# A change to a kernel

A Trainium2 kernel in raw Bass. Each change is traced through the code before it is run; then its result is given, and at the end why.

## The inputs

From the reference program:

~~~python
kernel_name = 'mk_gnn_preln_d2_gnn_r32_623a99'
~~~

The reference program's inputs, by name, type and shape:

~~~text
x: float32 [3125, 64]
src: int32 [103125]
dst: int32 [103125]
edge_attr_64: float32 [103125, 64]
edge_weight: float32 [103125]
L0_gnn_We1: float32 [192, 64]
L0_gnn_be1: float32 [64]
L0_gnn_We2: float32 [64, 64]
L0_gnn_be2: float32 [64]
L0_gnn_We3: float32 [64, 64]
L0_gnn_be3: float32 [64]
L0_gnn_Wn1: float32 [128, 64]
L0_gnn_bn1: float32 [64]
L0_gnn_Wn2: float32 [64, 64]
L0_gnn_bn2: float32 [64]
L0_gnn_Wn3: float32 [64, 64]
L0_gnn_bn3: float32 [64]
L1_gnn_var_u: float32 [64, 8]
L1_gnn_var_c: float32 [8]
L1_gnn_var_w: float32 [8, 64, 64]
L1_gnn_var_b: float32 [64]
~~~

## The kernel

This version passes the check below. Parts that the changes do not touch are left out, as marked.

~~~python
from contextlib import ExitStack
import concourse.bass as bass
from concourse import mybir
F32 = mybir.dt.float32
I32 = mybir.dt.int32
BF16 = mybir.dt.bfloat16
ALU = mybir.AluOpType
ACT = mybir.ActivationFunctionType
AX_X = mybir.AxisListType.X
N = 3125
E = 103125
D = 64
M = 8
P = 125
NB = N // P
NT = E // P
TG = 3
NG = NT // TG
GE = TG * P
PAIRS = NG // 2
TRASH = N
LANES = 128
ROWS = N + 2 * P
IC = 75
NIC = NT // IC
DC = D + 1
ZC = M * D
RB = 4
TURNS = NG // RB
WG = 16
WM = WG * M
PARTS = 3
WP = WG * PARTS
# ... lines 34 to 38 left out
NOC = -(-NB // OB)
EPS = 1e-5
KEY = 4096.0
# ... lines 42 to 49 stand in the diff
    return c * CW, min(N, c * CW + CW)
def out_blocks(c):
    return c * OB, min(NB, c * OB + OB)
def build_gnn(nc, a, out):
    tA = nc.dram_tensor("table_src", (N, D), F32, kind="Internal").ap()
    tB = nc.dram_tensor("table_dst", (N, D), F32, kind="Internal").ap()
    tU = nc.dram_tensor("table_logit_src", (N, M), F32, kind="Internal").ap()
    tB3 = nc.dram_tensor("table_dst_parts", (N * PARTS, D), BF16, kind="Internal").ap()
    tU3 = nc.dram_tensor("table_logit_src_parts", (N * PARTS, M), BF16, kind="Internal").ap()
    tV = nc.dram_tensor("table_logit_dst", (N, M), F32, kind="Internal").ap()
    tZ = nc.dram_tensor("table_value_dst", (N * M, D), F32, kind="Internal").ap()
    tZrow = tZ.rearrange("(n m) f -> n (m f)", m=M)
# ... lines 62 to 68 stand in the diff
        def sb(name, shape, dt=F32):
            return ctx.enter_context(nc.sbuf_tensor(name, shape, dt))
        def sem(name):
            return ctx.enter_context(nc.semaphore(name))
        bank = [ctx.enter_context(nc.psum_tensor(f"bank{k}", [128, 512], F32)) for k in range(8)]
# ... lines 74 to 86 left out
        w_u = sb("w_u", [DC, 2 * M])
        vb = sb("vb", [P, D])
        eps_col = sb("eps_col", [P, 1])
# ... lines 90 to 96 stand in the diff
        dst_f = sb("dst_f", [P, NT])
        wgt = sb("wgt", [P, NT])
        key_back = sb("key_back", [P, NT])
        base_g = sb("base_g", [P, NG])
        base_p = sb("base_p", [WP, NG])
        rel_g = sb("rel_g", [P, NT])
        first_of = sb("first_of", [1, NG], I32)
        span = sb("span", [P, 4])
        flag = sb("flag", [1, 8])
        flag_i = sb("flag_i", [1, 2], I32)
# ... lines 107 to 113 stand in the diff
        h = sb("h", [P, NB, D])
        hv = sb("hv", [P, NB, HV])
        st = sb("st", [P, 4, NB])
# ... lines 117 to 122 left out
        sq = ab[:, :, 0:D]
        yT = sT[0:D, :]
        smf = sm[:].rearrange("p q b f -> p (q b f)")
# ... lines 126 to 133 stand in the diff
        H1 = sb("H1", [DC, RB, GE])
        H2 = sb("H2", [P, RB, TG, DC])
        KBT = sb("KBT", [WP, RB, GE], I32)
        OT = sb("OT", [WP, RB, GE], BF16)
        BW = sb("BW", [WP, RB, D], BF16)
        OE = sb("OE", [P, RB, TG, WG])
        slot_s = sb("slot_s", [LANES, RB, TG], I32)
        G = sb("G", [LANES, RB, TG, HW])
        UW = sb("UW", [WP, RB, M], BF16)
        EQW = sb("EQW", [P, TG, 2, LL])
        found = sb("found", [P, NT, 2])
        Q = sb("Q", [P, 2, TG, M, WG])
        R = sb("R", [DC, M, RB, WG])
        L = sb("L", [P, RB, TG, M])
        EX = sb("EX", [P, RB, TG, M])
# ... lines 149 to 161 stand in the diff
        zrow = ab[:].rearrange("p b f -> p (b f)")[:, 0:2 * ZC].rearrange("p (j f) -> p j f", j=2)
        Zf = Z[:].rearrange("p j q f -> p (j q f)")
        zero = Zf[:, 0:(NB + 1) * DC].rearrange("p (b f) -> p b f", f=DC)
        key_w = Zf[0:IC, 0:2 * NIC * P].rearrange("p (c e t) -> p c e t", e=P, t=2)
        key_raw = hv[0:IC].rearrange("p b f -> p (b f)")[:, 0:NIC * P].rearrange("p (c e) -> p c e", e=P)
        b_parts = G[0:P].rearrange("p j q f -> p (j q f)").bitcast(BF16)[:, 0:NB * PARTS * D].rearrange(
# ... lines 168 to 173 stand in the diff
        const_ready = sem("const_ready")
        pool_memset = sem("pool_memset")
        dve_step = sem("dve_step")
# ... lines 177 to 192 left out
        sp_go = sem("sp_go")
        sum_dve, sum_pe, sum_act = sem("sum_dve"), sem("sum_pe"), sem("sum_act")
        sum1_dve = sem("sum1_dve")
        sT_ready = sem("sT_ready")
        flag_ready = sem("flag_ready")
        proof_ready = sem("proof_ready")
# ... lines 199 to 205 stand in the diff
        u_out, v_out, hv_out = sem("u_out"), sem("v_out"), sem("hv_out")
        b_split, b_out, u_split = sem("b_split"), sem("b_out"), sem("u_split")
        proof_dve, proof_pe = sem("proof_dve"), sem("proof_pe")
        x_load = [sem(f"x_load{j}") for j in range(RB)]
        kbt_load = [[sem(f"kbt_load{l}_{j}") for j in range(RB)] for l in range(2)]
# ... lines 211 to 218 stand in the diff
        u_Q, u_agg, u_R, u_y, u_acc = (sem(f"u_{n}") for n in ("Q", "agg", "R", "y", "acc"))
        slots_ready = [sem(f"slots_ready{l}") for l in range(2)]
        slots_g = sem("slots_g")
# ... lines 222 to 273 left out
        DEPTH = 6
        DEPTH1 = 2 * RB + 1
        def over_groups(eng, body, depth=DEPTH):
            for s in range(2 * RB):
                body(s // RB, s % RB)
            with eng.Fori(2, TURNS) as t:
                for j in range(RB):
                    body(t, j)
            for s in range(TURNS * RB, NG + depth):
                body(s // RB, s % RB)
        def back(step, t, j, k):
            jk = (j - k) % RB
            tk = t + (j - k - jk) // RB
            if not isinstance(t, int) or 0 <= RB * tk + jk < NG:
                step(tk, jk)
        def done(eng, counter, t, j, k=0):
            g = RB * t + j - k
            if not isinstance(t, int) or g >= 0:
                eng.wait_ge(counter, g + 1)
# ... lines 293 to 308 left out
        def _(sp):
            sp.dma_start(rawi[:, 0], a["src"].rearrange("(c q p) -> q c p", q=IC, p=P)).then_inc(idx_in, 16)
            sp.dma_start(rawi[:, 1], a["dst"].rearrange("(c q p) -> q c p", q=IC, p=P)).then_inc(idx_in, 16)
            sp.dma_start(raw[:, 2], a["edge_weight"].rearrange("(c q p) -> q c p", q=IC, p=P)).then_inc(idx_in, 16)
# ... lines 313 to 335 left out
            with sp.If(flag_):
                def rows0w(t, j):
                    g = RB * t + j
                    done(sp, f_T, t, j, RB)
                    sp.dma_start(X[0:P, j, :, 0:D], edge_in[bass.ds(g * GE, GE), :].rearrange("(q p) f -> p q f", p=P)
                                 ).then_inc(x_load[j], 16)
                    done(sp, f_OT, t, j, RB)
# ... lines 343 to 348 stand in the diff
                    sp.dma_start(BW[:, j, :], tB3[bass.ds(first * PARTS, WP), :]).then_inc(bw_load[j], 16)
                sp.wait_ge(b_split, PARTS)
# ... lines 351 to 356 stand in the diff
                sp.wait_ge(zero_ready[0], 1)
                for q in range(TG):
                    sp.dma_start(sum0[q][0:N + P].rearrange(nodes, p=P), zero).then_inc(zero_out[0], 16)
                def rows0(i, j):
# ... lines 361 to 363 left out
                    sp.dma_start(X[0:P, j, :, 0:D], edge_in[bass.ds(g * GE, GE), :].rearrange("(q p) f -> p q f", p=P)
# ... lines 365 to 371 left out
                for q in range(TG):
                    sp.wait_ge(scat[0][q], 16 * NG)
# ... lines 374 to 384 left out
            def rows1w(t, j):
                g = RB * t + j
                done(sp, u_OT, t, j, RB)
                sp.sem_inc(sp_go, 1)
# ... lines 389 to 391 left out
                sp.sem_inc(sp_go, 1)
                first = sp.value_load(first_of[0:1, bass.ds(g, 1)], min_val=0, max_val=N - WG)
                sp.dma_start(UW[:, j, :], tU3[bass.ds(first * PARTS, WP), :]).then_inc(uw_load[j], 16)
# ... lines 395 to 399 left out
            with sp.Else():
# ... lines 401 to 417 left out
                for q in range(TG):
                    sp.wait_ge(scat[1][q], 16 * NG)
# ... lines 420 to 427 left out
        def _(pool):
# ... lines 429 to 452 left out
            def gathers0w(t, j):
                done(pool, slots_ready[0], t, j)
                pool.sem_inc(pool_go, 1)
# ... lines 456 to 459 left out
            def gathers1w(t, j):
                done(pool, slots_ready[1], t, j)
                pool.sem_inc(pool_go, 1)
# ... lines 463 to 466 left out
            def gathers(l, i, j):
                g = 2 * i + j
                pool.wait_ge((slots_ready[0], slots_g)[l], g + 1)
                pool.sem_inc(pool_go, 1)
# ... lines 471 to 483 left out
            def scatters(l, i, j):
                g = 2 * i + j
                for q in range(TG):
                    pool.wait_ge(scat[l][q], 16 * g)
                    pool.sem_inc(retired[l], 1)
                pool.wait_ge(dve_g[l], g * (DVE0, DVE1)[l] + (D0_C, D1_C)[l] + 2 * (DVE0, DVE1)[l])
                pool.sem_inc(pool_go, 1)
# ... lines 491 to 507 left out
            with pool.Else():
                pool.wait_ge(keys_out, 64)
# ... lines 510 to 514 left out
            pool.wait_ge(keys_out, 64)
# ... lines 516 to 526 left out
            with pool.If(proof_):
                pool.sem_inc(pool_go, 1)
# ... lines 529 to 537 left out
        def _(act):
# ... lines 539 to 542 left out
            def slots(l, i, j):
                g = 2 * i + j
                act.copy(slot_s[0:P, j, :], src_i[:, bass.ds(g * TG, TG)])
                act.copy(slot_d[:, j, :], dst_i[:, bass.ds(g * TG, TG)]).then_inc((slots_ready[0], slots_g)[l], 1)
            norm_std("", 0, NB)
            for c in range(NCH):
                lo, hi = chunk_cols(c)
                done_pe(act, ("hT", c))
                act.copy(hT[0:D, lo:hi], bank[c % 2][0:D, 0:hi - lo]).then_inc(act_step, 1)
# ... lines 552 to 557 left out
            act.copy(XT[0:D, 0, 0:DC], bank[5][0:D, 0:DC]).then_inc(act_step, 1)
            done_pe(act, "w3n")
            act.copy(w3[:], bank[6][0:DC, 0:D]).then_inc(act_step, 1)
            def group0(i, j):
                g = 2 * i + j
                act.wait_ge(pe_g[0], (g + 2) * PE0 + P0_T)
                act.copy(XT[:, j, :], bank[j % 2][:, 0:GE]).then_inc(act_g[0], 1)
                slots(0, i + 1, j)
                act.wait_ge(pe_g[0], (g + 2) * PE0 + P0_H1)
                act.activation(H1[0:D, j, :], bank[2 + j % 2][0:D, 0:GE], ACT.Relu).then_inc(act_g[0], 1)
                act.wait_ge(pe_g[0], (g + 2) * PE0 + P0_H2)
                act.activation(H2[:, j, :, 0:D], bank[4 + j % 2][0:P, 0:TG * D].rearrange("p (q f) -> p q f", q=TG),
# ... lines 570 to 572 left out
            act.sem_inc(act_g[0], 2 * ACT0)
            act.sem_inc(act_g[1], 2 * ACT1)
# ... lines 575 to 587 stand in the diff
                done(act, f_T, t, j)
                done(act, f_h1, t, j, RB)
                act.copy(XT[:, j, :], bank[j % 2][:, 0:GE]).then_inc(f_XT, 1)
                slots_w(0, t + 1, j)
            def hidden1_w(t, j):
                done(act, f_h1, t, j)
                done(act, f_h2, t, j, RB)
                act.activation(H1[0:D, j, :], bank[2 + j % 2][0:D, 0:GE], ACT.Relu).then_inc(f_H1, 1)
            def hidden2_w(t, j):
                done(act, f_h2, t, j)
                done(act, f_seg, t, j, RB)
                act.activation(H2[:, j, :, 0:D], bank[4 + j % 2][0:P, 0:TG * D].rearrange("p (q f) -> p q f", q=TG),
                               ACT.Relu).then_inc(f_H2, 1)
            def body0w(t, j):
# ... lines 602 to 612 stand in the diff
                    slots_w(0, 0, j)
                edge_keys()
                over_groups(act, body0w)
            with act.Else():
# ... lines 617 to 619 left out
                with act.Fori(0, PAIRS) as i:
# ... lines 621 to 623 left out
                for c in range(NCH):
                    lo, hi = chunk_cols(c)
                    act.wait_ge(sum_pe, c + 1)
                    act.copy(sT[:, lo:hi], bank[c % 2][0:DC, 0:hi - lo]).then_inc(sum_act, 1)
                act.wait_ge(sum_act, NCH)
                act.sem_inc(sT_ready, 1)
# ... lines 630 to 638 left out
            for half, chunks in HALVES:
                norm_std(half, *blocks_in(chunks))
                for c in chunks:
                    lo, hi = chunk_cols(c)
                    done_pe(act, ("h'T", c))
                    act.copy(hT[0:D, lo:hi], bank[c % 2][0:D, 0:hi - lo]).then_inc(act_step, 1)
# ... lines 645 to 666 left out
            with act.If(proof_):
                act.sem_inc(slots_g, 1)
            with act.Else():
                for b in range(NB):
# ... lines 671 to 673 left out
                    act.copy(zrow[:, b % 2, :], bank[2 + b % 2][0:P, :]).then_inc(z_act, 1)
# ... lines 675 to 681 left out
        def _(dve):
# ... lines 683 to 685 left out
            def win(ins):
                windows[0] += 1
                ins.then_inc(win_dve, 1)
                dve.wait_ge(win_dve, windows[0])
            def layer_norm(t, b0, b1, to):
# ... lines 691 to 696 left out
                step(dve.tensor_tensor(sqs, hs, hs, ALU.mult))
                done_dve(dve, ("sq", t))
                step(dve.tensor_reduce(st[:, 1, b0:b1], sqs, AX_X, ALU.add))
                done_act(dve, ("std", t))
                step(dve.reciprocal(st[:, 3, b0:b1], st[:, 2, b0:b1]))
                done_dve(dve, ("rstd", t))
                step(dve.tensor_tensor(hs, hs, st[:, 3, b0:b1].unsqueeze(2).to_broadcast([P, b1 - b0, D]), ALU.mult))
                done_dve(dve, ("norm", t))
# ... lines 705 to 710 stand in the diff
            step(dve.tensor_copy(raw[:, 0:2], rawi))
            done_dve(dve, "rawf")
            dve.wait_ge(x_in, 16)
            layer_norm("", 0, NB, h[:])
            dve.wait_ge(weights_in, 16 * WL)
            step(dve.tensor_scalar(w_u[0:D, 0:M], w_u[0:D, M:2 * M], -1.0, None, ALU.mult))
# ... lines 717 to 739 left out
            win(dve.tensor_reduce(span[:, 0:1], rel_g[:], AX_X, ALU.max))
            win(dve.tensor_reduce(span[:, 1:2], rel_g[:], AX_X, ALU.min))
            win(dve.tensor_scalar(span[:, 2:3], span[:, 0:1], float(1 - WG), None, ALU.add))
            win(dve.tensor_scalar(span[:, 3:4], span[:, 1:2], -1.0, None, ALU.mult))
            WIN_SPAN.append(windows[0] + 1)
            win(dve.tensor_reduce(span[:, 0:1], span[:, 2:4], AX_X, ALU.max))
            dve.wait_ge(win_pe, 2)
            win(dve.tensor_reduce(flag[:, 0:1], bank[4][0:1, 0:P], AX_X, ALU.max))
            win(dve.tensor_scalar(flag[:, 1:2], flag[:, 0:1], 0.0, None, ALU.is_le))
# ... lines 749 to 754 stand in the diff
            dve.sem_inc(dve_g[1], 2 * DVE1)
            dve.wait_ge(const_ready, CONSTS)
            def equal_rows(l, i, j, keys):
                g = 2 * i + j
                base, s = (g + 2) * (DVE0, DVE1)[l], dve_g[l]
                kf = keys[:, bass.ds(g * TG, TG)]
                dve.wait_ge(rows_in[l][j], (i + 1) * (32, 16)[l])
                dve.wait_ge(pe_g[l], (g + 1) * (PE0, PE1)[l])
                dve.tensor_tensor(S[:, j], KB[:, j, :].rearrange("p (q f) -> p q f", q=TG),
                                  kf.unsqueeze(2).to_broadcast([P, TG, P]), ALU.is_equal).then_inc(s, 1)
                dve.wait_ge(s, base + D0_S)
                dve.tensor_tensor(SL[:], S[:, j], tri[:].unsqueeze(1).to_broadcast([P, TG, P]),
                                  ALU.mult).then_inc(s, 1)
                dve.wait_ge(s, base + D0_SL)
                dve.tensor_reduce(dd[:, 0], SL[:], AX_X, ALU.add).then_inc(s, 1)
                dve.wait_ge(s, base + D0_CNT)
                dve.tensor_scalar(dd[:, 1], dd[:, 0], 1.0, None, ALU.min).then_inc(s, 1)
                dve.tensor_scalar(dd[:, 2], kf, -1.0, trash[:, 0:1], ALU.mult, ALU.add).then_inc(s, 1)
                dve.wait_ge(s, base + D0_OFF)
                dve.tensor_tensor(dd[:, 3], dd[:, 1], dd[:, 2], ALU.mult).then_inc(s, 1)
# ... lines 775 to 777 left out
            def group0(i, j):
# ... lines 779 to 783 left out
                dve.tensor_tensor(X[0:P, j, :, D:2 * D], X[0:P, j, :, D:2 * D], Y[:, j], ALU.add).then_inc(dve_g[0], 1)
# ... lines 785 to 787 left out
            def window_t(l, t, j):
                dve.wait_ge(kbt_load[l][j], (t + 1) * 16)
                done(dve, (f_h1, u_U)[l], t, j, RB)
                dve.tensor_scalar(OT[:, j, :], KBT[:, j, :], base_p[:, bass.ds(RB * t + j, 1)], None,
                                  ALU.is_equal).then_inc((f_OT, u_OT)[l], 1)
            def window_e(t, j):
                done(dve, f_seg, t, j, RB)
                dve.tensor_tensor(OE[:, j], iota_g[:].unsqueeze(1).to_broadcast([P, TG, WG]),
                                  rel_g[:, bass.ds((RB * t + j) * TG, TG)].unsqueeze(2).to_broadcast([P, TG, WG]),
                                  ALU.is_equal).then_inc(f_OE, 1)
            def add_window(t, j):
                done(dve, f_seg, t, j)
                done(dve, f_acc, t, j, 1)
# ... lines 801 to 818 stand in the diff
                of_b = ab[:, :, D:2 * D]
                done_act(dve, ("ab", NCH - 1))
                for k in range(PARTS):
                    dve.tensor_copy(b_parts[:, :, k, :], of_b).then_inc(b_split, 1)
# ... lines 823 to 836 stand in the diff
                with dve.Fori(0, PAIRS) as i:
                    group0(i, 0)
                    group0(i, 1)
# ... lines 840 to 845 left out
            def on_deg(ins):
                degs[0] += 1
                ins.then_inc(deg_dve, 1)
                dve.wait_ge(deg_dve, degs[0])
            dve.wait_ge(deg_pe, 1)
            on_deg(dve.tensor_copy(deg[:, 0, :], bank[7][0:P, 0:NB]))
            on_deg(dve.tensor_reduce(proof[:, 2:3], deg[:, 0, :], AX_X, ALU.max))
            on_deg(dve.tensor_scalar(proof[:, 1:2], proof[:, 2:3], float(LL), None, ALU.is_gt))
            on_deg(dve.tensor_reduce(proof[:, 3:4], pairs[:], AX_X, ALU.add))
            dve.wait_ge(deg_pe, 2)
            on_deg(dve.tensor_copy(deg_up[:, 0, :], bank[7][0:P, 2 * NB:3 * NB]))
            k, from_ = 1, 0
            while k < NB:
                on_deg(dve.tensor_copy(deg_up[:, 1 - from_, 0:k], deg_up[:, from_, 0:k]))
                on_deg(dve.tensor_tensor(deg_up[:, 1 - from_, k:], deg_up[:, from_, k:], deg_up[:, from_, 0:NB - k],
                                         ALU.add))
                k, from_ = 2 * k, 1 - from_
            on_deg(dve.tensor_tensor(deg_up[:, from_, :], deg_up[:, from_, :], deg[:, 0, :], ALU.subtract))
            on_deg(dve.tensor_tensor(deg_up[:, from_, :], deg_up[:, from_, :], bank[7][0:P, NB:2 * NB], ALU.subtract))
            on_deg(dve.tensor_scalar(deg[:, 1, :], deg_up[:, from_, :], 2.0, 0.0, ALU.mult, ALU.max))
            dve.tensor_scalar(start_i[0:P, :], deg[:, 1, :], 2.0 * E, None, ALU.min).then_inc(start_ready, 1)
# ... lines 867 to 883 left out
            def group1(i, j):
# ... lines 885 to 891 left out
                dve.tensor_reduce(r4[:, 0], L[:, j], AX_X, ALU.max).then_inc(s, 1)
# ... lines 893 to 896 left out
                dve.tensor_reduce(r4[:, 1], EX[:, j], AX_X, ALU.add).then_inc(s, 1)
# ... lines 898 to 900 left out
                dve.tensor_tensor(r4[:, 3], r4[:, 2], wgt[:, bass.ds(g * TG, TG)], ALU.mult).then_inc(s, 1)
                dve.wait_ge(s, base + D1_QS)
                dve.tensor_tensor(EX[:, j], EX[:, j], r4[:, 3].unsqueeze(2).to_broadcast([P, TG, M]),
                                  ALU.mult).then_inc(s, 1)
                dve.wait_ge(s, base + D1_QW)
                for q in range(TG):
                    zq = Z[:, j, q, 0:M * D].rearrange("p (m f) -> p m f", m=M)
                    last = dve.tensor_tensor(zq, zq, EX[:, j, q].unsqueeze(2).to_broadcast([P, M, D]), ALU.mult)
                last.then_inc(s, 1)
# ... lines 910 to 925 left out
            def reverse_edges(t, j):
                dve.wait_ge(g_gather[j], (t + 1) * 16 * TG)
                dve.tensor_tensor(EQW[:, :, 0, :], g_list[:, j, :, :, 0],
                                  edge_cols(key_back, t, j).unsqueeze(2).to_broadcast([P, TG, LL]),
                                  ALU.is_equal).then_inc(u_EQ, 1)
            def reverse_weights(t, j):
                done(dve, u_EQ, t, j)
                dve.tensor_tensor(EQW[:, :, 1, :], EQW[:, :, 0, :], g_list[:, j, :, :, 1], ALU.mult).then_inc(u_EW, 1)
# ... lines 934 to 941 left out
            def logits_max(t, j):
                done(dve, u_log, t, j)
                dve.tensor_reduce(r4[:, 0], L[:, j], AX_X, ALU.max).then_inc(u_max, 1)
# ... lines 945 to 948 left out
            def exp_sums(t, j):
                done(dve, u_EX, t, j)
                dve.tensor_reduce(r4[:, 1], EX[:, j], AX_X, ALU.add).then_inc(u_sum, 1)
            def denominators(t, j):
                done(dve, u_sum, t, j)
                dve.scalar_tensor_tensor(out=r4[:, 2], in0=edge_cols(found, t, j)[:, :, 0], scalar=1.0, in1=r4[:, 1],
                                         op0=ALU.max, op1=ALU.mult).then_inc(u_den, 1)
# ... lines 956 to 958 left out
            def edge_scales(t, j):
                done(dve, u_rec, t, j)
                dve.tensor_tensor(r4[:, 4], r4[:, 3], edge_cols(found, t, j)[:, :, 1], ALU.mult).then_inc(u_scale, 1)
            def head_weights(t, j):
                done(dve, u_scale, t, j)
                dve.tensor_tensor(EX[:, j], EX[:, j], r4[:, 4].unsqueeze(2).to_broadcast([P, TG, M]),
                                  ALU.mult).then_inc(u_head, 1)
            def window_places(t, j):
                dve.tensor_tensor(OE[:, j], iota_g[:].unsqueeze(1).to_broadcast([P, TG, WG]),
                                  edge_cols(rel_g, t, j).unsqueeze(2).to_broadcast([P, TG, WG]),
                                  ALU.is_equal).then_inc(u_OH, 1)
            def window_weights(t, j):
# ... lines 971 to 973 left out
                dve.tensor_tensor(Q[:, j % 2], OE[:, j].unsqueeze(2).to_broadcast([P, TG, M, WG]),
                                  EX[:, j].unsqueeze(3).to_broadcast([P, TG, M, WG]), ALU.mult).then_inc(u_Q, 1)
# ... lines 976 to 982 left out
            def on_proof(ins):
                proofs[0] += 1
                ins.then_inc(proof_dve, 1)
                dve.wait_ge(proof_dve, proofs[0])
            def body1w(t, j):
# ... lines 988 to 993 left out
                back(edge_scales, t, j, 2)
                back(head_weights, t, j, 2)
                back(window_weights, t, j, 2)
                back(reverse_edges, t, j, 1)
                back(logits, t, j, 1)
                back(reverse_weights, t, j, 1)
                back(logits_max, t, j, 1)
                back(reverse_sums, t, j, 1)
                back(logits_less_max, t, j, 1)
            dve.wait_ge(yT_zero, 1)
            over_groups(dve, body1w, DEPTH1)
            dve.wait_ge(u_found, NG)
            on_proof(dve.tensor_reduce(proof[:, 2:3], found[:, :, 0], AX_X, ALU.add))
            on_proof(dve.scalar_tensor_tensor(out=proof[:, 0:1], in0=proof[:, 3:4], scalar=-2.0, in1=proof[:, 2:3],
                                              op0=ALU.mult, op1=ALU.add))
            dve.wait_ge(proof_pe, 1)
            on_proof(dve.tensor_scalar(flag[:, 2:3], bank[0][0:1, 0:1], float(E), None, ALU.is_equal))
            on_proof(dve.tensor_scalar(flag[:, 3:4], bank[0][0:1, 1:2], 0.0, None, ALU.is_le))
            on_proof(dve.tensor_tensor(flag[:, 4:5], flag[:, 2:3], flag[:, 3:4], ALU.mult))
            on_proof(dve.tensor_tensor(flag[:, 5:6], flag[:, 4:5], flag[:, 1:2], ALU.mult))
            dve.wait_ge(u_acc, NG)
            dve.tensor_copy(flag_i[:, 1:2], flag[:, 5:6]).then_inc(proof_ready, 1)
# ... lines 1016 to 1023 left out
            with dve.Else():
# ... lines 1025 to 1035 left out
                dve.sem_inc(y_ready, NOC)
        @block.tensor
        def _(pe):
            def turn_nodes(name, chunks, of):
                for c in chunks:
                    if c >= 2:
                        done_act(pe, (name, c - 2))
                    for n, b in enumerate(chunk_blocks(c)):
                        last = pe.transpose(bank[c % 2][0:D, n * P:(n + 1) * P], of[:, b, 0:D], ident[0:P, 0:P])
                    last.then_inc(pe_step, 1)
            pe.wait_ge(const_ready, 2)
            done_dve(pe, "rawf")
            for k in range(6):
                what, half = k // 2, k % 2
                for n, c in enumerate(range(0, 6) if half == 0 else range(6, NIC)):
                    last = pe.transpose(bank[2 + k][0:P, n * IC:(n + 1) * IC], raw[:, what, c, :], ident[0:IC, 0:IC])
                last.then_inc(pe_step, 1)
# ... lines 1053 to 1056 left out
            pe.matmul(bank[2][0:P, 0:NG], ones[0:1, :], dst_f[0:1, 0:NT:TG], start=True, stop=True).then_inc(win_pe, 1)
# ... lines 1058 to 1060 left out
            for c in range(NCH):
                if c >= 2:
                    done_act(pe, ("ab", c - 2))
                for n, b in enumerate(chunk_blocks(c)):
                    last = pe.matmul(bank[c % 2][0:P, n * 2 * D:(n + 1) * 2 * D], hT[:, b * P:(b + 1) * P], w_ab[:],
                                     start=True, stop=True)
                last.then_inc(pe_step, 1)
            pe.transpose(bank[5][0:D, 0:DC], w3[:], ident[0:DC, 0:DC]).then_inc(pe_step, 1)
            done_act(pe, "w3T")
            pe.matmul(bank[6][0:DC, 0:D], XT[0:D, 0, 0:DC], wn1a[:], start=True, stop=True).then_inc(pe_step, 1)
# ... lines 1071 to 1073 left out
            pe.sem_inc(pe_g[0], 2 * PE0)
            pe.sem_inc(pe_g[1], 2 * PE1)
            def group0(i, j):
# ... lines 1077 to 1079 left out
                for q in range(TG):
                    last = pe.transpose(bank[j % 2][:, q * P:(q + 1) * P], X[0:P, j, q, :], ident[0:P, 0:P])
                last.then_inc(pe_g[0], 1)
                pe.wait_ge(act_g[0], (g + 2) * ACT0 + A0_XT)
                pe.matmul(bank[2 + j % 2][0:D, 0:GE], w_ex[:], XT[:, j, :], start=True, stop=True).then_inc(pe_g[0], 1)
                pe.wait_ge(act_g[0], (g + 2) * ACT0 + A0_H1)
                for q in range(TG):
                    last = pe.matmul(bank[4 + j % 2][0:P, q * D:(q + 1) * D], H1[:, j, q * P:(q + 1) * P], w2[:],
                                     start=True, stop=True)
                last.then_inc(pe_g[0], 1)
                pe.wait_ge(act_g[0], (g + 2) * ACT0 + A0_H2)
                for q in range(TG):
                    last = pe.matmul(bank[6 + j % 2][0:P, q * DC:(q + 1) * DC], S[:, j, q, :], H2[:, j, q, :],
                                     start=True, stop=True)
                last.then_inc(pe_g[0], 1)
            def fill(to):
                pe.matmul(to[:, 0:384], filler[:, 0:128], filler[:], start=True, stop=True)
            def turn_w(t, j):
# ... lines 1098 to 1101 left out
                for q in range(TG):
                    last = pe.transpose(bank[j % 2][:, q * P:(q + 1) * P], X[0:P, j, q, :], ident[0:P, 0:P])
                last.then_inc(f_T, 1)
            def layer1_w(t, j):
# ... lines 1106 to 1111 left out
                pe.matmul(bank[2 + j % 2][0:D, 0:GE], BW[:, j, :], OT[:, j, :], start=False, stop=True
                          ).then_inc(f_h1, 1)
            def layer2_w(t, j):
# ... lines 1115 to 1117 left out
                for q in range(TG):
                    last = pe.matmul(bank[4 + j % 2][0:P, q * D:(q + 1) * D], H1[:, j, q * P:(q + 1) * P], w2[:],
                                     start=True, stop=True)
                last.then_inc(f_h2, 1)
            def segment_w(t, j):
                done(pe, f_acc, t, j, 2)
                fill(bank[6 + j % 2])
                done(pe, f_H2, t, j)
                done(pe, f_OE, t, j)
                for q in range(TG):
                    last = pe.matmul(bank[6 + j % 2][0:DC, 0:WG], H2[:, j, q, :], OE[:, j, q, :],
                                     start=(q == 0), stop=(q == TG - 1))
                last.then_inc(f_seg, 1)
            def body0w(t, j):
                back(turn_w, t, j, 0)
                back(layer1_w, t, j, 1)
                back(layer2_w, t, j, 2)
                back(segment_w, t, j, 3)
            flag_ = load_flag(pe)
            with pe.If(flag_):
                over_groups(pe, body0w)
            with pe.Else():
                with pe.Fori(0, PAIRS) as i:
# ... lines 1141 to 1144 left out
                for c in range(NCH):
                    if c >= 2:
                        pe.wait_ge(sum_act, c - 1)
                    for n, b in enumerate(chunk_blocks(c)):
                        last = pe.transpose(bank[c % 2][0:DC, n * P:(n + 1) * P], sm[0:P, 0, b, :], ident[0:P, 0:P])
                    last.then_inc(sum_pe, 1)
            def degrees():
                for b in range(NB):
                    last = pe.matmul(bank[7][0:P, b:b + 1], sT[:, b * P:(b + 1) * P], ident[0:DC, D:DC],
                                     start=True, stop=True)
                last.then_inc(deg_pe, 1)
# ... lines 1156 to 1161 left out
            for k in range(NCH + 2):
# ... lines 1163 to 1180 left out
                if k >= 2:
# ... lines 1182 to 1185 left out
                    for n, b in enumerate(chunk_blocks(c)):
                        last = pe.matmul(bank[4 + c % 2][0:P, n * D:(n + 1) * D], nT2[:, b * P:(b + 1) * P], wn3[:],
                                         start=True, stop=True)
                    last.then_inc(pe_step, 1)
            for half, chunks in HALVES:
# ... lines 1191 to 1193 left out
                for b in range(*blocks_in(chunks)):
                    last = pe.matmul(bank[6][0:P, b * 2 * M:(b + 1) * 2 * M], hT[:, b * P:(b + 1) * P], w_u[:],
                                     start=True, stop=True)
                last.then_inc(pe_step, 1)
            def group1(i, j):
                g = 2 * i + j
                pe.wait_ge(dve_g[1], (g + 2) * DVE1 + D1_Z)
                for q in range(TG):
                    for m in range(M):
                        last = pe.matmul(bank[6 + j % 2][0:P, q * D:(q + 1) * D], S[:, j, q, :],
                                         Z[:, j, q, m * D:(m + 1) * D], start=(m == 0), stop=(m == M - 1))
                last.then_inc(pe_g[1], 1)
            def logits_w(t, j):
# ... lines 1207 to 1209 left out
                for q in range(TG):
                    last = pe.matmul(bank[4 + j % 2][0:P, q * M:(q + 1) * M], OT[:, j, q * P:(q + 1) * P],
                                     UW[:, j, :], start=True, stop=True)
                last.then_inc(u_U, 1)
            def aggregate_w(t, j):
                done(pe, u_Q, t, j)
                done(pe, u_R, t, j, 2)
                for q in range(TG):
                    last = pe.matmul(bank[2 + j % 2][0:D, 0:WM], G[0:P, j, q, 0:D],
                                     Q[:, j % 2, q].rearrange("p m n -> p (m n)"), start=(q == 0), stop=(q == TG - 1))
                last.then_inc(u_agg, 1)
            def outputs_w(t, j):
# ... lines 1222 to 1224 left out
                if not isinstance(t, int) or t > 0:
                    pe.wait_ge(u_acc, RB * t)
                for m in range(M):
                    last = pe.matmul(bank[6][0:D, 0:RB * WG], w_z[:, m, :], R[:, m].rearrange("c j n -> c (j n)"),
                                     start=(m == 0), stop=(m == M - 1))
                last.then_inc(u_y, 1)
            def body1w(t, j):
                back(logits_w, t, j, 0)
                back(outputs_w, t, j, 3)
                back(aggregate_w, t, j, 2)
            over_groups(pe, body1w, DEPTH1)
            pe.wait_ge(proof_dve, 2)
            pe.matmul(bank[0][0:1, 0:2], ones[:, 0:1], proof[:, 0:2], start=True, stop=True).then_inc(proof_pe, 1)
            proof_ = load_proof(pe)
            with pe.If(proof_):
                for c in range(NOC):
                    b0, b1 = out_blocks(c)
                    for b in range(b0, b1):
                        last = pe.transpose(bank[1 + c][0:P, (b - b0) * D:(b - b0 + 1) * D], yT[:, b * P:(b + 1) * P],
                                            ident[0:D, 0:D])
                    last.then_inc(y_pe, 1)
# ... lines 1246 to 1273 left out
~~~

## The check

Each version is built for the chip and then run in the instruction-level simulator with its race detector on. The run must end, and the outputs must be finite and agree with the reference within bounds. A version can fail by a data race, a semaphore race, a deadlock, NaN or inf, wrong values, a read of memory that it has not written, or a refusal by the build. The simulator fills memory that was never written with NaN and refuses most reads of bytes that still belong to an earlier tile.

## Change 1, to the kernel above

~~~diff
--- before.py
+++ after.py
@@ -42,8 +42,6 @@
 LL = 64
 HV = D + M
 HW = HV + 2 * LL
-SHIFTS = TURNS - 2
-EP = E // P
 def chunk_blocks(c):
     return range(c * CB, min(NB, c * CB + CB))
 def chunk_cols(c):
@@ -62,7 +60,7 @@
     tH = nc.dram_tensor("table_node_and_list", (N, HW), F32, kind="Internal").ap()
     tE = nc.dram_tensor("keys_and_weights", (2 * (E + LL),), F32, kind="Internal").ap()
     tE1 = tE.rearrange("(r c) -> r c", c=1)
-    tK = nc.dram_tensor("keys", (E + EP,), F32, kind="Internal").ap()
+    tK = nc.dram_tensor("keys", (E + LL,), I32, kind="Internal").ap()
     sum0 = [nc.dram_tensor(f"sum0_{q}", (ROWS, DC), F32, kind="Internal").ap() for q in range(TG)]
     sum1 = [nc.dram_tensor(f"sum1_{q}", (ROWS, D), F32, kind="Internal").ap() for q in range(TG)]
     with ExitStack() as ctx:
@@ -90,7 +88,8 @@
         iota_g = sb("iota_g", [P, WG])
         part = sb("part", [WP, 1])
         node_of = sb("node_of", [WP, 1])
-        no_key = sb("no_key", [1, EP])
+        no_key = sb("no_key", [1, 2 * LL])
+        no_key_i = sb("no_key_i", [1, LL], I32)
         src_i = sb("src_i", [P, NT + RB * TG], I32)
         dst_i = sb("dst_i", [P, NT + RB * TG], I32)
         src_f = sb("src_f", [P, NT])
@@ -107,7 +106,10 @@
         deg = sb("deg", [P, 2, NB])
         deg_up = sb("deg_up", [P, 2, NB])
         start_i = sb("start_i", [LANES, NB], I32)
-        pairs = sb("pairs", [P, SHIFTS + 1])
+        key_own = sb("key_own", [P, NT])
+        HK = sb("HK", [P, RB, TG, LL], I32)
+        same = sb("same", [P, 2, TG, LL], BF16)
+        pairs = sb("pairs", [P, NT])
         proof = sb("proof", [P, 4])
         filler = sb("filler", [128, 384], BF16)
         x = sb("x", [P, NB, D])
@@ -126,8 +128,6 @@
         raw = smf[0:IC, 0:3 * NIC * P].rearrange("p (k c e) -> p k c e", k=3, e=P)
         rawi = ab[0:IC].rearrange("p b f -> p (b f)")[:, 0:2 * NIC * P].bitcast(I32).rearrange(
             "p (k c e) -> p k c e", k=2, e=P)
-        KS = smf[0:P, 0:EP + SHIFTS]
-        KQ = smf[0:P, EP + SHIFTS:2 * EP + SHIFTS]
         lists = smf[:, 0:NB * 2 * LL].rearrange("p (b f) -> p b f", b=NB)
         X = sb("X", [128, RB, TG, 2 * D])
         XT = sb("XT", [128, RB, GE])
@@ -149,13 +149,14 @@
         r4 = sb("r4", [P, 5, TG])
         g_list = G[0:P, :, :, HV:HW].rearrange("p j q (k t) -> p j q k t", t=2)
         Y = sb("Y", [P, 2, TG, D])
-        KB = sb("KB", [P, 2, GE], I32)
-        S = sb("S", [P, 2, TG, P])
-        SL = sb("SL", [P, TG, P])
         dd = sb("dd", [P, 4, TG])
-        C = sb("C", [P, 2, TG, DC])
         slot_d = sb("slot_d", [P, 2, TG], I32)
         slot_c = sb("slot_c", [P, 2, TG], I32)
+        Gf = G[0:P].rearrange("p j q f -> p (j q f)")
+        KB = Gf[:, 0:2 * GE].bitcast(I32).rearrange("p (j e) -> p j e", j=2)
+        S = Gf[:, 2 * GE:4 * GE].rearrange("p (j q e) -> p j q e", j=2, q=TG)
+        SL = Gf[:, 4 * GE:5 * GE].rearrange("p (q e) -> p q e", q=TG)
+        C = Gf[:, 5 * GE:5 * GE + 2 * TG * DC].rearrange("p (j q f) -> p j q f", j=2, q=TG)
         U = sb("U", [P, 2, TG, M])
         V = sb("V", [P, 2, TG, M])
         Z = sb("Z", [P, 2, TG, ZC])
@@ -168,6 +169,7 @@
             "p (b k f) -> p b k f", k=PARTS, f=D)
         u_parts = sb("u_parts", [P, NB, PARTS, M], BF16)
         u_rest = sb("u_rest", [P, NB, M])
+        key_int = h[0:IC].rearrange("p b f -> p (b f)")[:, 0:NIC * P].bitcast(I32).rearrange("p (c e) -> p c e", e=P)
         weights_in = sem("weights_in")
         idx_in = sem("idx_in")
         x_in = sem("x_in")
@@ -199,7 +201,8 @@
         win_dve = sem("win_dve")
         win_pe = sem("win_pe")
         keys_ready, keys_split = sem("keys_ready"), sem("keys_split")
-        keys_out, keys_in = sem("keys_out"), sem("keys_in")
+        keys_out = sem("keys_out")
+        hk_load = [sem(f"hk_load{j}") for j in range(RB)]
         deg_pe, deg_dve, start_ready = sem("deg_pe"), sem("deg_dve"), sem("start_ready")
         lists_in, lists_out = sem("lists_in"), sem("lists_out")
         yT_zero = sem("yT_zero")
@@ -211,8 +214,8 @@
         bw_load = [sem(f"bw_load{j}") for j in range(RB)]
         uw_load = [sem(f"uw_load{j}") for j in range(RB)]
         g_gather = [sem(f"g_gather{j}") for j in range(RB)]
-        f_T, f_XT, f_OT, f_h1, f_H1, f_h2, f_H2, f_OE, f_seg, f_acc, f_KQ = (
-            sem(f"f_{n}") for n in ("T", "XT", "OT", "h1", "H1", "h2", "H2", "OE", "seg", "acc", "KQ"))
+        f_T, f_XT, f_OT, f_h1, f_H1, f_h2, f_H2, f_OE, f_seg, f_acc, f_same = (
+            sem(f"f_{n}") for n in ("T", "XT", "OT", "h1", "H1", "h2", "H2", "OE", "seg", "acc", "same"))
         u_OT, u_U, u_log, u_max, u_L, u_EX, u_EQ, u_EW, u_found, u_sum, u_den, u_rec, u_scale, u_head, u_OH = (
             sem(f"u_{n}") for n in ("OT", "U", "log", "max", "L", "EX", "EQ", "EW", "found", "sum", "den", "rec",
                                     "scale", "head", "OH"))
@@ -343,6 +346,11 @@
                     sp.sem_inc(sp_go, 1)
                     sp.dma_start(KBT[:, j, :], a["dst"][bass.ds(g * GE, GE)].partition_broadcast(WP)
                                  ).then_inc(kbt_load[0][j], 16)
+                    done(sp, f_same, t, j, RB)
+                    sp.sem_inc(sp_go, 1)
+                    keys = tK[bass.ds(g * GE + 1, GE + LL - 1)]
+                    sp.dma_start(HK[:, j], bass.AP(keys.tensor, keys.offset, [[1, P], [P, TG], [1, LL]])
+                                 ).then_inc(hk_load[j], 16)
                     done(sp, f_h1, t, j, RB)
                     sp.sem_inc(sp_go, 1)
                     first = sp.value_load(first_of[0:1, bass.ds(g, 1)], min_val=0, max_val=N - WG)
@@ -351,6 +359,7 @@
                 sp.dma_start(tB3.rearrange("(b p k) f -> p b (k f)", p=P, k=PARTS),
                              b_parts.rearrange("p b k f -> p b (k f)")).then_inc(b_out, 16)
                 sp.wait_ge(b_out, 16)
+                sp.wait_ge(keys_out, 64)
                 over_groups(sp, lambda t, j: back(rows0w, t, j, 0))
             with sp.Else():
                 sp.dma_start(tB.rearrange(nodes, p=P), ab[:, :, D:2 * D]).then_inc(table_out, 16)
@@ -575,13 +584,14 @@
             def edge_keys():
                 act.wait_ge(keys_ready, 1)
                 act.copy(key_w[:, :, :, 0], key_raw)
+                act.copy(key_int, key_raw)
                 act.copy(key_w[:, :, :, 1], raw[:, 2]).then_inc(keys_split, 1)
                 act.wait_ge(keys_split, 1)
                 act.dma_start(tE[0:2 * E].rearrange("(c q p t) -> q c p t", q=IC, p=P, t=2), key_w
                               ).then_inc(keys_out, 16)
-                act.dma_start(tK[0:E].rearrange("(c q p) -> q c p", q=IC, p=P), key_raw).then_inc(keys_out, 16)
-                act.dma_start(tE[2 * E:].unsqueeze(0), no_key[:, 0:2 * LL]).then_inc(keys_out, 16)
-                act.dma_start(tK[E:].unsqueeze(0), no_key[:]).then_inc(keys_out, 16)
+                act.dma_start(tK[0:E].rearrange("(c q p) -> q c p", q=IC, p=P), key_int).then_inc(keys_out, 16)
+                act.dma_start(tE[2 * E:].unsqueeze(0), no_key[:]).then_inc(keys_out, 16)
+                act.dma_start(tK[E:].unsqueeze(0), no_key_i[:]).then_inc(keys_out, 16)
             def slots_w(l, t, j):
                 act.copy(slot_s[0:P, j, :], src_i[:, bass.ds((RB * t + j) * TG, TG)]).then_inc(slots_ready[l], 1)
             def turned_w(t, j):
@@ -602,11 +612,6 @@
                 back(turned_w, t, j, 0)
                 back(hidden1_w, t, j, 1)
                 back(hidden2_w, t, j, 2)
-                if isinstance(t, int) and (t, j) == (1, 0):
-                    act.wait_ge(keys_out, 64)
-                    act.dma_start(KS[:, 0:EP], tK[0:E].rearrange("(p i) -> p i", p=P)).then_inc(keys_in, 16)
-                    act.dma_start(KS[:, EP:], tK[EP:EP + E].rearrange("(p i) -> p i", p=P)[:, 0:SHIFTS]
-                                  ).then_inc(keys_in, 16)
             flag_ = load_flag(act)
             with act.If(flag_):
                 for j in range(RB):
@@ -705,6 +710,7 @@
                 step(dve.tensor_scalar(to, hs, 0.0, None, ALU.max))
             dve.memset(eps_col[:], EPS)
             dve.memset(no_key[:], -1.0)
+            dve.memset(no_key_i[:], -1)
             dve.memset(pairs[:], 0.0)
             win(dve.memset(ones[:], 1.0))
             dve.wait_ge(idx_in, 48)
@@ -749,6 +755,8 @@
             dve.tensor_copy(flag_i[:, 0:1], flag[:, 1:2]).then_inc(flag_ready, 1)
             dve.scalar_tensor_tensor(out=key_raw, in0=raw[:, 1], scalar=KEY, in1=raw[:, 0], op0=ALU.mult,
                                      op1=ALU.add).then_inc(keys_ready, 1)
+            win(dve.scalar_tensor_tensor(out=key_own[:], in0=dst_f[:], scalar=KEY, in1=src_f[:], op0=ALU.mult,
+                                         op1=ALU.add))
             win(dve.scalar_tensor_tensor(out=key_back[:], in0=src_f[:], scalar=KEY, in1=dst_f[:], op0=ALU.mult,
                                          op1=ALU.add))
             dve.sem_inc(dve_g[0], 2 * DVE0)
@@ -801,18 +809,20 @@
                 first = dve.value_load(first_of[0:1, bass.ds(RB * t + j, 1)], min_val=0, max_val=N - WG)
                 to = sT[:, bass.ds(first, WG)]
                 dve.tensor_tensor(to, to, bank[6 + j % 2][0:DC, 0:WG], ALU.add).then_inc(f_acc, 1)
-            def same_keys(t):
-                dve.tensor_tensor(KQ, KS[:, 0:EP], KS[:, bass.ds(t - 1, EP)], ALU.is_equal).then_inc(f_KQ, 1)
-            def count_same(t):
-                dve.wait_ge(f_KQ, t - 1)
-                dve.tensor_reduce(pairs[:, bass.ds(t - 1, 1)], KQ, AX_X, ALU.add)
+            def same_next(t, j):
+                dve.wait_ge(hk_load[j], (t + 1) * 16)
+                for q in range(TG):
+                    last = dve.tensor_scalar(same[:, j % 2, q, :], HK[:, j, q, :],
+                                             key_own[:, bass.ds((RB * t + j) * TG + q, 1)], None, ALU.is_equal)
+                last.then_inc(f_same, 1)
+            def count_same(t, j):
+                done(dve, f_same, t, j)
+                dve.tensor_reduce(pairs[:, bass.ds((RB * t + j) * TG, TG)], same[:, j % 2], AX_X, ALU.add)
             def body0w(t, j):
                 back(lambda t, j: window_t(0, t, j), t, j, 0)
-                if not isinstance(t, int) and j == 1:
-                    same_keys(t)
+                back(same_next, t, j, 2)
                 back(window_e, t, j, 2)
-                if not isinstance(t, int) and j == 1:
-                    count_same(t)
+                back(count_same, t, j, 2)
                 back(add_window, t, j, 3)
             flag_ = load_flag(dve)
             with dve.If(flag_):
@@ -823,14 +833,7 @@
                     if k < PARTS - 1:
                         dve.wait_ge(b_split, k + 1)
                         win(dve.tensor_tensor(of_b, of_b, b_parts[:, :, k, :], ALU.subtract))
-                for s in range(2 * RB):
-                    body0w(s // RB, s % RB)
-                dve.wait_ge(keys_in, 32)
-                with dve.Fori(2, TURNS) as t:
-                    for j in range(RB):
-                        body0w(t, j)
-                for s in range(TURNS * RB, NG + DEPTH):
-                    body0w(s // RB, s % RB)
+                over_groups(dve, body0w)
                 dve.wait_ge(f_acc, NG)
                 dve.sem_inc(sT_ready, 1)
             with dve.Else():
~~~

### Trace

1. The diff, in order.
- Constants `SHIFTS` and `EP` go.
- `tK` becomes int32 with E+LL elements.
- `no_key` shrinks to [1,128]; `no_key_i` [1,64] int32 is new.
- New buffers: `key_own` [P,825], `HK` [P,4,3,64] int32, `same` [P,2,3,64] bf16. `pairs` grows to [P,825].
- Views `KS` and `KQ` over `sm` go.
- `KB`, `S`, `SL`, `C` become views of `G`.
- `key_int` is an int32 view of `h`.
- Semaphores: `keys_in` and `f_KQ` go; `hk_load[0..3]` and `f_same` arrive.
- SP loads `HK` per group and waits `keys_out` 64 before its loop.
- ACT writes `key_int` and sends int32 keys; its `KS` loads go.
- DVE memsets `no_key_i`, computes `key_own`, and runs `same_next`/`count_same` per group through `over_groups`.

2. Constants. NT=825, NG=275, GE=375, TURNS=68, so groups are 0..274 with 274=4*68+2. Removed bytes per partition: KB 3000, S 3000, SL 1500, C 1560, `no_key` 2788, together 11848. Added: 256+3300+3072+768+3032=10428. SBUF use shrinks. Three more semaphores is a small growth.

3. Does the overlapping source stay inside `tK`? `keys = tK[bass.ds(g * GE + 1, GE + LL - 1)]` spans 438 elements. The pattern reaches at most 124+250+63=437. For g=0 it covers 1..438; for g=137, 51376..51813; for g=274, 102751..103188. `tK` has 103189 elements, so the last index fits exactly. Elements E..E+63 come from `no_key_i`, 64 values. A repeated source is allowed, and the destination `HK[:, j]` is [125,3,64] with each element named once and partitions in dim 0.

4. Does row p, q of `HK` belong to the edge in `key_own`? The index load `(c q p) -> q c p` with its transposes puts edge (75c+q)*125+p at column 75c+q, partition p. Group g, q is column 3g+q, edge 375g+125q+p. `HK` starts one after that edge. `key_own` takes column `(RB*t+j)*TG+q`, which is the same one. Both keys are dst*4096+src, at most 3124*4097=12799028, below 2^24, so the int32 conversion to fp32 is exact. The filler -1 matches nothing.

5. Is counting 64 distances enough, where 66 were counted before? The proof flag multiplies in `is_gt LL` on the largest degree, requiring zero. With equal destinations adjacent and degree at most 64, duplicates lie at most 63 apart. Both versions count the same pairs. Without adjacent destinations the window flag's span test governs instead, and that test is unchanged. `pairs` columns 0..824 are each written once on the window path and are zero otherwise.

6. Who writes the bytes of `tK`? `act.copy(key_int, key_raw)` is followed on ACT by the copy carrying `.then_inc(keys_split, 1)`, then `act.wait_ge(keys_split, 1)`, then the DMAs. The Trainium skill's PSUM page states that the ScalarE queue is strict FIFO, so the later copy's increment covers the earlier one. Types match: int32 to int32, so no cast is asked of HWDGE. `no_key` and `no_key_i` are memset long before `keys_ready` on DVE, whose increment ACT waits for. Lengths: 128 into `tE[2E:]`, 64 into `tK[E:]`. Four DMAs give 64, and SP waits `keys_out, 64` before any `HK` load.

7. Is `h` free when ACT writes `key_int`? 11*125=1375 elements fit in 1600. ACT passed `done_pe(act, ("hT", c))` for every chunk before this, so PE has read `h`, and PE's reads follow the layer norm that wrote it. The next visible use is the second normalisation. On the window path DVE reaches it only after `same_next` has waited on `hk_load`, which SP issued after `keys_out` 64. Thus the DMA read of `h` is over. The residual appears to live in `x`; a later read of the old `h` is not shown, and some node-update lines are left out.

8. `HK` reuse. SP at group g waits `done(sp, f_same, t, j, RB)`, value g-3, i.e. group g-4 compared. Group 4 waits for 1, group 137 for 134, group 274 for 271. DVE waits `hk_load[j] >= (t+1)*16`; last for j=2 is t=68, 1104, equal to 69 loads of 16. Only one load per slot is in flight, since the next requires the consumer's increment, so partial DMA counts cannot mix. `f_same` increments on the last q only; the three `tensor_scalar` run in DVE order.

9. `same` reuse, both ways. `count_same` waits `f_same >= g+1`, closing the read after write. `same_next(g+2)` overwrites what `count_same(g)` read. Between them `count_same(g+1)` waits for `f_same >= g+2`, an increment by `same_next(g+1)`, which sits behind `count_same(g)` in the FIFO. The overwrite is ordered.

10. Is the last `pairs` write ordered with the later reduce? `count_same(274)` runs at step 276, `add_window(274)` at 277, with `f_acc` to 275; DVE then executes `dve.wait_ge(f_acc, NG)`. The reduce comes after it.

11. Can SP's new wait form a cycle? SP at g needs `same_next(g-4)`, in DVE step g-2. That step needs KBT g-2 and everything through step g-3, i.e. `f_seg` for g-6. PE gives it in step g-3 with X(g-3) and BW(g-4), all issued by SP before g. The new start wait needs ACT's `edge_keys()`, which runs before ACT's loop and needs only `keys_ready`, given before DVE loads its flag. No cycle.

12. Operands. `tensor_scalar` with int32 input, fp32 [P,1] scalar and bf16 output is the form `window_t` uses. The reduce takes bf16 0/1 values into fp32, so no low-precision sum. `key_own` reads `src_f` and `dst_f` just before `key_back` reads them, and `win` waits each time; `WIN_SPAN` is recorded earlier, so the added count shifts nothing there.

13. Views in `G`: 1875+390=2265 floats within 2400. The views printed in use belong to fallback bodies, while `b_parts` belongs to the window path. The `sm` loads that `KS` needed are gone; pool still waits `keys_out` 64, after ACT's read of `raw[:, 2]`. The fallback's own ordering on `G` is partly left out.

14. Weighing. No fault follows from the printed lines. The riskiest new access is the `HK` load through a hand-built `bass.AP` with a loop-dependent `keys.offset`; its bounds close at 103188 and its ordering closes at `sp.wait_ge(keys_out, 64)` and `done(sp, f_same, t, j, RB)`. Residual doubt lies in how that offset is carried and in unseen users of `h` and `G`. The forecast is a pass.

Verdict before the run: it passes the check (chance of passing: 80 in 100).

### Result

The version passed the check. It also gave the right result on a Trainium2 chip.

## Why change 1 passed

A near version failed with a data race:

~~~text
RaceCondition: Single-core race (core 0)
WRITE(X) without proper synchronization with prior op WRITE(X) which is Activation instruction #23, but this WRITE is only synchronized with Activation instructions through #18. The current op is SDMA packets on SWDGE queue 0 (qPoolDynamic) engines 0,1,2,3,4,5,6,7,8,9,10,11,12,13,14,15 (#0 on engine 0).
Prior Instruction I-1998 : ACT TensorCopy out=[dt.int32@X_set:[[1536, 75], [1, 1375]]] in=[dt.float32@hv_set:[[1800, 75], [1, 1375]]] 
[cut]
~~~

From that version to this one (the hunks that bear on the fault; 8 others are left out):

~~~diff
--- before.py
+++ after.py
@@ -171,5 +170,5 @@
         u_parts = sb("u_parts", [P, NB, PARTS, M], BF16)
         u_rest = sb("u_rest", [P, NB, M])
-        key_int = X[0:IC].rearrange("p j q f -> p (j q f)")[:, 0:NIC * P].bitcast(I32).rearrange("p (c e) -> p c e", e=P)
+        key_int = h[0:IC].rearrange("p b f -> p (b f)")[:, 0:NIC * P].bitcast(I32).rearrange("p (c e) -> p c e", e=P)
         weights_in = sem("weights_in")
         idx_in = sem("idx_in")
~~~

It holds because the int32 key staging lies in memory that nothing rewrites before the key DMA has read it. `key_int` is now 1375 elements per partition of `h`. PE has already read `h` when ACT writes it: ACT has passed `done_pe(act, ("hT", c))` for each chunk. On the window path, SP executes `sp.wait_ge(keys_out, 64)` before any `HK` load, and DVE waits `hk_load[j]` in `same_next` long before the second normalisation.

The near version placed the same view in `X`. Its message names ACT's int32 copy from `hv` into `X` (1375 elements on 75 partitions, so `act.copy(key_int, key_raw)`) against a later write of `X` by DMA packets on `qPoolDynamic`. That DMA was ordered only with Activation instructions through #18; the copy is #23. The message does not name the DMA instruction; it is likely a first `gathers0w`. Its printed wait is `done(pool, slots_ready[0], t, j)`, and ACT raises that semaphore in `slots_w(0, 0, j)` before `edge_keys()`. The remaining gather lines are left out. SP's `keys_out` wait did not order that Pool DMA.

The deciding rule comes from the message: two writes of the same bytes, one by an engine and one by a DMA, need a synchronisation that covers the earlier one. The other eight hunks between the two versions are not printed; the message reports the race on `X`, the buffer under the view that the printed hunk moves.

The trace in hindsight. The forecast was right. Step 7 decided it: it checks the earlier readers of `h` and the next writer, and finds the chain through `keys_out` and `hk_load`. The recount of steps 2, 3, 8 and 13 agrees: 11848 and 10428 bytes, last index 103188, waits 1, 134 and 271, count 1104, 2265 of 2400 floats. Step 5's "the window flag's span test governs instead" is a guess; the printed lines do not show that the span test forces adjacency. Step 7's "appears to live in `x`" and step 13's fallback ordering rest on left-out lines. The result settles the use of `h` for the check's inputs, and the hand-built `bass.AP` of step 14 if those inputs take the window path.

To carry over. When a staging view is laid over an existing buffer, list every later writer of that buffer on every queue, DMA included, and check that its wait covers the staging write and the DMA that reads the staging view, not just an increment issued before that write on the same engine.
